# GAT layernorm kernel: closing arithmetic moved from Vector to GpSimd, Vector compares run one quad ahead, adjacency ring and score loads re-cut

A Trainium2 kernel in raw Bass, reviewed for correctness before it was run.

## The reference

~~~python
import numpy as np
import jax
import jax.numpy as jnp
def _softmax(x, axis=-1):
    return jax.nn.softmax(x, axis=axis)
def _gelu(x):
    return jax.nn.gelu(x, approximate=True)
def _silu(x):
    return jax.nn.silu(x)
def _sigmoid(x):
    return jax.nn.sigmoid(x)
def _layernorm(x, axis=-1, eps=1e-05):
    m = jnp.mean(x, axis=axis, keepdims=True)
    v = jnp.var(x, axis=axis, keepdims=True)
    return (x - m) / jnp.sqrt(v + eps)
def _scatter_add(tgt, idx, src, axis=0):
    return tgt.at[idx].add(src)
def _segment_sum(src, seg, n):
    return jax.ops.segment_sum(src, seg, n)
kernel_name = 'mk_adj_resnorm_d1_adj_r2_20b569'
def setup_inputs(seed: int=0):
    np.random.seed(seed)
    _w = jnp.asarray
    def _rec_inputs():
        import jax
        import jax.numpy as jnp
        _gk = jax.random.key(seed)
        x = 0.0002141 + 1 * jax.random.normal(jax.random.fold_in(_gk, 1), (8192, 128), jnp.float32)
        _a = jax.random.bernoulli(jax.random.fold_in(_gk, 2), 0.000976562, (8192, 8192))
        _a = jnp.logical_or(_a, jnp.swapaxes(_a, -1, -2))
        _a = jnp.logical_or(_a, jnp.eye(8192, dtype=bool))
        adj = _a.astype(jnp.int32)
        return (x, adj)
    x, adj = _rec_inputs()
    def _L0_gnn_setup():
        import jax, jax.numpy as jnp
        import numpy as np
        N, IN_DIM, OUT_DIM, K = (3072, 128, 32, 4)
        NEG_SLOPE = 0.2
        key = jax.random.key(seed)
        k1, k2, k3, k4 = jax.random.split(key, 4)
        h = jax.random.normal(k1, (N, IN_DIM), dtype=jnp.float32)
        adj = jax.random.randint(k2, (N, N), 0, 2, dtype=jnp.int32)
        W = jax.random.normal(k3, (OUT_DIM * K, IN_DIM), dtype=jnp.float32) * (1.414 / np.sqrt(IN_DIM))
        a = jax.random.normal(k4, (K, 2 * OUT_DIM), dtype=jnp.float32) * (1.414 / np.sqrt(OUT_DIM))
        return {'h': h, 'adj': adj, 'W': W, 'a': a}
    _L0_gnn_all = _L0_gnn_setup()
    _L0_gnn_in = {k: v for k, v in _L0_gnn_all.items() if k in ('W', 'a')}
    del _L0_gnn_all
    return {'x': x, 'adj': adj, 'L0_gnn_W': _L0_gnn_in['W'], 'L0_gnn_a': _L0_gnn_in['a']}
def reference(x, adj, L0_gnn_W, L0_gnn_a):
    import jax
    import jax.numpy as jnp
    def _L0_gnn_ref(h, adj, W, a):
        import jax, jax.numpy as jnp
        import numpy as np
        N, IN_DIM, OUT_DIM, K = (3072, 128, 32, 4)
        NEG_SLOPE = 0.2
        n = h.shape[0]
        Wh = (h @ W.T).reshape(n, K, OUT_DIM).transpose(1, 0, 2)
        a1 = a[:, :OUT_DIM]
        a2 = a[:, OUT_DIM:]
        score_src = jnp.einsum('knd,kd->kn', Wh, a1)[:, :, None]
        score_dst = jnp.einsum('knd,kd->kn', Wh, a2)[:, None, :]
        e = jax.nn.leaky_relu(score_src + score_dst, NEG_SLOPE)
        e = jnp.where((adj == 0)[None, :, :], -jnp.inf, e)
        alpha = jax.nn.softmax(e, axis=-1)
        alpha = jnp.nan_to_num(alpha, nan=0.0)
        h_prime = jnp.einsum('kij,kjd->kid', alpha, Wh)
        return h_prime.transpose(1, 0, 2).reshape(n, K * OUT_DIM)
    x = _layernorm(x + _L0_gnn_ref(x, adj, L0_gnn_W, L0_gnn_a), axis=-1)
    return x
_drawn_inputs = setup_inputs
def setup_inputs(seed=0):
    import zlib
    import numpy as np
    out = dict(_drawn_inputs(seed))
    spreads = {}
    factors = {}
    for name, (base, spread) in spreads.items():
        noise = np.random.default_rng([zlib.crc32(name.encode()), seed]).standard_normal(out[name].shape)
        drawn = base * np.exp(spread * noise) if base else spread * noise
        out[name] = jnp.asarray(drawn.astype(out[name].dtype))
    for name, factor in factors.items():
        out[name] = (out[name] * factor).astype(out[name].dtype)
    return out
~~~

## The kernel before

This version passed the check below.

~~~python
from contextlib import ExitStack
import concourse.bass as bass
from concourse import mybir
def gat_layernorm(nc, x, adj, W, a, out):
    fp32, bf16, fp16, i32 = mybir.dt.float32, mybir.dt.bfloat16, mybir.dt.float16, mybir.dt.int32
    u8, i8, fp8 = mybir.dt.uint8, mybir.dt.int8, mybir.dt.float8e4
    ALU = mybir.AluOpType
    ACT = mybir.ActivationFunctionType
    AX = mybir.AxisListType
    P = 128
    N, D_IN = x.shape
    HEADS, D_OUT = a.shape[0], a.shape[1] // 2
    D_ALL = HEADS * D_OUT
    SLOPE, EPS = 0.2, 1e-5
    STEEP = 2.0 ** 40
    EXPONENT_BITS = 0x7F800000
    TINY = 1e-37
    ONES = 0x01010101
    U, E = 2, 2
    IB = U * E
    ROWS = IB * P
    GROUPS = N // ROWS
    QUADS = N // ROWS
    JB = N // P
    XT = N // ROWS
    NA = 4
    N8 = 2
    NS = 4
    NL = 2
    WORDS = ROWS * IB // 4
    HC = D_OUT + 1
    BP, FP = 3, 2
    BC, FC = BP * HC, FP * HC
    CH = BC + FC
    CHUNKS = IB * HEADS
    PER_BANK = 512 // CH
    BANKS = -(-CHUNKS // PER_BANK)
    USED = PER_BANK * CH
    PC = D_ALL + 2 * HEADS
    TJ = 512 // (HEADS * HC)
    UNITS = -(-JB // TJ)
    NU = BANKS // 2
    NX = 4
    DVE_TILES = [(3, 3), (2, 3)]
    POOL_TILES = [(3, 2), (2, 2), (1, 2), (3, 1), (2, 1)]
    ACT_TILES = [(n, h) for n in range(IB) for h in range(HEADS) if (n, h) not in DVE_TILES + POOL_TILES]
    ctx = ExitStack()
    with ctx:
        def sb(name, shape, dt):
            return ctx.enter_context(nc.sbuf_tensor(name, shape, dt))
        def sem(name):
            return ctx.enter_context(nc.semaphore(name))
        G_words = sb("G", [P, JB, HEADS * BC], bf16)
        G = G_words[:, :, :].rearrange("p j (h s c) -> p j h s c", h=HEADS, s=BP)
        F = sb("F", [P, JB, HEADS, FP, HC], fp16)
        s_all = sb("s_all", [P, 2, HEADS, ROWS], fp32)
        adj_t = sb("adj_t", [P, NA, IB, ROWS], i32)
        edge = sb("edge", [P, N8, IB, ROWS], i8)
        step = sb("step", [P, NS, HEADS, WORDS], i32)
        rest = sb("rest", [P, NL, HEADS, WORDS], i32)
        xr = sb("xr", [P, 2, IB, D_IN], fp32)
        res, y = xr[:, 0], xr[:, 1]
        edge16 = edge[:, :, :, :].bitcast(bf16)
        step_u8, step_f8, rest_f8 = (
            t[:, :, :, :].bitcast(dt).rearrange("p n h (u i e) -> p n h u i e", u=U, e=E)
            for t, dt in ((step, u8), (step, fp8), (rest, fp8)))
        S_words = step[:, :, :, :].rearrange("p n h w -> p (n h w)").bitcast(fp32)
        w_sb, identf, proj = S_words[:, 0:D_IN], S_words[:, D_IN:D_IN + P], S_words[:, D_IN + P:D_IN + P + PC]
        a_blk = sb("a_blk", [P, 2 * HEADS], fp32)
        identb = sb("identb", [P, P], bf16)
        zeros = sb("zeros", [P, 2], bf16)
        a_col = sb("a_col", [P, 2], fp32)
        sd = sb("sd", [P, 2, JB, HEADS], fp32)
        d_steep, d_neg = sd[:, 0], sd[:, 1]
        x_sb = adj_t[:, :, :, :].rearrange("p n b r -> p (n b r)").bitcast(fp32).rearrange(
            "p (t b f) -> p t b f", t=XT, b=IB)
        Bv, Fv = (s_all[:, 1, h, 0:JB * HEADS].rearrange("p (j h) -> p j h", h=HEADS) for h in range(2))
        alpha = sb("alpha", [P, JB, HEADS], fp32)
        beta = sb("beta", [P, JB, HEADS], fp32)
        d_part = sb("d_part", [P, HEADS], fp32)
        d_max = sb("d_max", [P, HEADS], fp32)
        wh_part = sb("wh_part", [P, 2 * XT], fp32)
        wh_big = sb("wh_big", [P, 2], fp32)
        sigma = sb("sigma", [P, 2], fp32)
        late = sb("late", [P, CHUNKS * CH], fp32)
        xT = late[:, 0:NX * ROWS].rearrange("p (n r) -> p n r", n=NX)
        zs = late[:, 0:JB * HEADS].rearrange("p (j h) -> p j h", h=HEADS)
        left = late[:, JB * HEADS:JB * HEADS + NU * TJ * HEADS * HC].rearrange("p (n j h c) -> p n j h c", n=NU, h=HEADS, c=HC)
        s_rows = late[:, NX * ROWS:NX * ROWS + 2 * P].rearrange("p (n r) -> p n r", n=2)
        acc_sb = late[:, :].rearrange("p (k c) -> p k c", c=CH)
        rden = sb("rden", [P, IB, HEADS], fp32)
        stats = sb("stats", [P, IB, 6], fp32)
        mv = sb("mv", [P, IB, 2], fp32)
        rstd = sb("rstd", [P, IB], fp32)
        eps_t = sb("eps_t", [P, 1], fp32)
        shift = sb("shift", [P, IB], fp32)
        half_t = sb("half_t", [P, IB], fp32)
        Wh = G_words[:, :, :].bitcast(fp32)[:, :, 0:HEADS * HC].rearrange("p j (h c) -> p j h c", h=HEADS)
        bank = [ctx.enter_context(nc.psum_tensor(f"bank{n}", [P, 512], fp32)) for n in range(8)]
        acc, tr = bank[0:BANKS], bank[BANKS:8]
        wide_G, wide_F = ([acc[2 * n + k][:, 0:TJ * HEADS * HC].rearrange("p (j h c) -> p j h c", h=HEADS, c=HC)
                           for n in range(NU)] for k in range(2))
        edgeT16 = [t[:, :].bitcast(bf16).rearrange("p (u i) -> p u i", u=U) for t in tr]
        edgeT8 = [t[:, :].bitcast(i8).rearrange("p (u i e) -> p u i e", u=U, e=E) for t in tr]
        edgeT = [t[:, :].bitcast(i32).unsqueeze(1).to_broadcast([P, HEADS, WORDS]) for t in tr]
        sT = nc.dram_tensor("sT_scratch", [HEADS, N], fp32, kind="Internal").ap()
        x_v = x.rearrange("(t u p e) f -> t p u e f", u=U, p=P, e=E)
        o_v = out.rearrange("(t u p e) f -> t p u e f", u=U, p=P, e=E)
        adj_v = adj.rearrange("(g u p e) (q n) -> g q p u e n", u=U, p=P, e=E, n=ROWS)
        sT_v = sT.rearrange("h (t n) -> t h n", n=ROWS)
        sT_rows = sT.rearrange("h (n j p) -> n j h p", n=2, p=P)
        def blocks(t):
            return t.rearrange("p (u e) f -> p u e f", u=U)
        consts_set = sem("consts_set")
        w_loaded = sem("w_loaded")
        a_set = sem("a_set")
        x_loaded = [sem(f"x_loaded{n}") for n in range(XT)]
        xT_psum = sem("xT_psum")
        xT_copied = sem("xT_copied")
        wT_psum = sem("wT_psum")
        proj_set = sem("proj_set")
        wh_psum = sem("wh_psum")
        wh_copied = sem("wh_copied")
        sT_psum = sem("sT_psum")
        s_copied = sem("s_copied")
        s_stored = sem("s_stored")
        s_loaded = [sem(f"s_loaded{n}") for n in range(2)]
        d_part_set = sem("d_part_set")
        d_max_set = sem("d_max_set")
        args_set = sem("args_set")
        d_set = sem("d_set")
        exps_set = sem("exps_set")
        wide_set = sem("wide_set")
        G0_set = sem("G0_set")
        F0_set = sem("F0_set")
        left_set = sem("left_set")
        G1_set = sem("G1_set")
        G2_set = sem("G2_set")
        f_set = sem("f_set")
        adj_loaded = [sem(f"adj_loaded{n}") for n in range(NA)]
        edge_set = sem("edge_set")
        transposed = sem("transposed")
        act_compared = sem("act_compared")
        quad_past = sem("quad_past")
        pool_compared = sem("pool_compared")
        step_set = sem("step_set")
        rest_set = sem("rest_set")
        rest_done = sem("rest_done")
        acc_done = sem("acc_done")
        acc_act = sem("acc_act")
        res_loaded = sem("res_loaded")
        var_set = sem("var_set")
        rstd_set = sem("rstd_set")
        shift_set = sem("shift_set")
        y_set = sem("y_set")
        stored = sem("stored")
        dve_chain = sem("dve_chain")
        def chunks_of(b):
            return min(PER_BANK, CHUNKS - b * PER_BANK)
        def quad_no(g, q):
            return g * QUADS + q
        def unit(m):
            return slice(m * TJ, min(m * TJ + TJ, JB))
        def at(eng, n):
            return n if isinstance(n, int) else eng.snap(n)
        block = ctx.enter_context(nc.Block())
        LEAD = 4
        SCALED = 14
        def done(n):
            return n + LEAD
        @block.sync
        def _(sync):
            sync.sem_inc(stored, 16 * LEAD)
            sync.dma_start(w_sb, W[:, :]).then_inc(w_loaded, 16)
            for side in range(2):
                sync.dma_start(a_col[:, side:side + 1], a[:, side * D_OUT:(side + 1) * D_OUT].rearrange("h (c o) -> h c o", o=1)
                               ).then_inc(w_loaded, 16)
            for t in range(XT):
                sync.dma_start(blocks(x_sb[:, t]), x_v[t]).then_inc(x_loaded[t], 16)
            def load_s(g, n):
                src = sT_v[g].unsqueeze(0).to_broadcast([P, HEADS, ROWS])
                sync.dma_start(s_all[:, n], src).then_inc(s_loaded[n], 16)
            def load_adj(g, q):
                k = quad_no(g, q)
                if k < NA:
                    sync.wait_ge(xT_psum, (k + 1) * XT // NA)
                else:
                    sync.wait_ge(edge_set, k - NA + 1)
                for u in range(U):
                    sync.dma_start(adj_t[:, q % NA, u * E:(u + 1) * E], adj_v[g, q, :, u]).then_inc(adj_loaded[q % NA], 16)
            def store_rows(g):
                sync.wait_ge(y_set, done(g + 1))
                sync.dma_start(o_v[g], blocks(y)).then_inc(stored, 16)
            def load_rows(g):
                sync.dma_start(blocks(res), x_v[g]).then_inc(res_loaded, 16)
            for g in range(GROUPS):
                for q in range(QUADS):
                    load_adj(g, q)
                    if g == 0 and q + 1 == NA:
                        for n in range(2):
                            sync.wait_ge(s_copied, n + 1)
                            sync.dma_start(sT_rows[n], s_rows[:, n]).then_inc(s_stored, 16)
                        sync.wait_ge(s_stored, 32)
                        load_s(0, 0)
                    if q == 4 and g > 0:
                        if g > 1:
                            store_rows(g - 2)
                        load_rows(g - 1)
                    if q == 6 and g + 1 < GROUPS:
                        if g == 0:
                            sync.wait_ge(wide_set, UNITS)
                        else:
                            sync.wait_ge(rest_done, quad_no(g, 0))
                        load_s(g + 1, (g + 1) % 2)
            store_rows(GROUPS - 2)
            load_rows(GROUPS - 1)
            store_rows(GROUPS - 1)
            sync.wait_ge(stored, 16 * done(GROUPS))
        @block.gpsimd
        def _(pool):
            nc.gpsimd.memset(a_blk[:, :], 0.0)
            nc.gpsimd.memset(zeros[:, :], 0.0)
            nc.gpsimd.memset(eps_t[:, :], EPS)
            nc.gpsimd.memset(half_t[:, :], -0.5)
            nc.gpsimd.memset(Wh[:, :, :, D_OUT], 1.0)
            nc.gpsimd.memset(identb[:, :], 0.0)
            nc.gpsimd.memset(identf, 0.0).then_inc(consts_set, 1)
            pool.wait_ge(consts_set, 1)
            nc.gpsimd.affine_select(out=identb[:, :], in_=identb[:, :], compare_op=ALU.not_equal, fill=1.0,
                                    base=0, pattern=[[-1, P]], channel_multiplier=1).then_inc(consts_set, 1)
            nc.gpsimd.affine_select(out=identf, in_=identf, compare_op=ALU.not_equal, fill=1.0,
                                    base=0, pattern=[[-1, P]], channel_multiplier=1).then_inc(consts_set, 1)
            def take_edges(k):
                pool.wait_ge(adj_loaded[k % NA], 16 * U * (k // NA + 1))
                if k >= N8:
                    pool.wait_ge(transposed, k - N8 + 1)
                nc.gpsimd.tensor_scalar(edge[:, k % N8], adj_t[:, k % NA], 1.0, -1.0, ALU.min, ALU.max).then_inc(edge_set, 1)
            def inverse_deviation(g):
                pool.wait_ge(var_set, done(g + 1))
                nc.gpsimd.tensor_tensor(rstd[:, :], mv[:, :, 1], half_t[:, :], ALU.pow).then_inc(rstd_set, 1)
            for k in range(N8):
                take_edges(k)
            pool.wait_ge(d_part_set, 1)
            nc.gpsimd.partition_all_reduce(d_max[:, :], d_part[:, :], P, bass.bass_isa.ReduceOp.max).then_inc(d_max_set, 1)
            pool.wait_ge(d_part_set, 2)
            nc.gpsimd.partition_all_reduce(wh_big[:, 1:2], wh_big[:, 0:1], P, bass.bass_isa.ReduceOp.max).then_inc(d_max_set, 1)
            for m in range(UNITS):
                pool.wait_ge(G1_set, m + 1)
                blk = unit(m)
                nc.gpsimd.tensor_tensor(G[:, blk, :, 2, :], left[:, m % NU, 0:blk.stop - blk.start], G[:, blk, :, 1, :],
                                        ALU.subtract).then_inc(G2_set, 1)
            pool.wait_ge(d_set, 1)
            for g in range(GROUPS):
                if POOL_TILES:
                    pool.wait_ge(s_loaded[g % 2], 16 * (g // 2 + 1))
                for q in range(QUADS):
                    k = quad_no(g, q)
                    if k > 1:
                        pool.wait_ge(quad_past, k - 1)
                    if POOL_TILES:
                        if k >= NS:
                            pool.wait_ge(rest_done, k - NS + 1)
                        for n, h in POOL_TILES:
                            last = nc.gpsimd.tensor_scalar(step_u8[:, k % NS, h, n // E, :, n % E], s_all[:, g % 2, h],
                                                           STEEP, d_steep[:, q * IB + n, h:h + 1], ALU.mult, ALU.add)
                        last.then_inc(pool_compared, 1)
                    if k + N8 < GROUPS * QUADS:
                        take_edges(k + N8)
                    if q == 11 and g > 0:
                        inverse_deviation(g - 1)
            inverse_deviation(GROUPS - 1)
        @block.scalar
        def _(act):
            act.sem_inc(acc_act, BANKS + LEAD)
            act.sem_inc(y_set, LEAD)
            act.wait_ge(consts_set, 1)
            nc.scalar.activation(sigma[:, 0:1], eps_t[:, :], ACT.Exp)
            def copy_x(t):
                act.wait_ge(xT_psum, t + 1)
                if t >= NX:
                    act.wait_ge(wh_psum, t - NX + 1)
                nc.scalar.copy(xT[:, t % NX], tr[t % 2][:, :]).then_inc(xT_copied, 1)
            for t in range(XT):
                copy_x(t)
                if t == 1:
                    act.wait_ge(wT_psum, 1)
                    nc.scalar.copy(proj, acc[BANKS - 1][:, 0:PC]).then_inc(proj_set, 1)
            act.wait_ge(args_set, 1)
            nc.scalar.activation(Fv[:, :, :], Bv[:, :, :], ACT.Exp, scale=SLOPE).then_inc(exps_set, 1)
            act.wait_ge(exps_set, 1)
            nc.scalar.activation(Bv[:, :, :], Bv[:, :, :], ACT.Exp).then_inc(exps_set, 1)
            for n in range(2):
                act.wait_ge(sT_psum, n + 1)
                nc.scalar.copy(s_rows[:, n], tr[n][:, 0:P]).then_inc(s_copied, 1)
            act.wait_ge(args_set, 2)
            nc.scalar.activation(alpha[:, :, :], alpha[:, :, :], ACT.Exp)
            nc.scalar.activation(beta[:, :, :], beta[:, :, :], ACT.Exp).then_inc(exps_set, 1)
            def second_part(m):
                act.wait_ge(left_set, m + 1)
                blk = unit(m)
                nc.scalar.copy(G[:, blk, :, 1, :], left[:, m % NU, 0:blk.stop - blk.start]).then_inc(G1_set, 1)
            for m in range(UNITS):
                act.wait_ge(wide_set, m + 1)
                blk = unit(m)
                n = blk.stop - blk.start
                nc.scalar.copy(G[:, blk, :, 0, :], wide_G[m % NU][:, 0:n]).then_inc(G0_set, 1)
                nc.scalar.copy(F[:, blk, :, 0, :], wide_F[m % NU][:, 0:n]).then_inc(F0_set, 1)
                if m > 0:
                    second_part(m - 1)
            second_part(UNITS - 1)
            def take_sums(g):
                act.wait_ge(var_set, done(g))
                for b in range(BANKS):
                    n_ch = chunks_of(b)
                    act.wait_ge(acc_done, at(act, g * BANKS + b + 1))
                    nc.scalar.copy(late[:, b * USED:b * USED + n_ch * CH], acc[b][:, 0:n_ch * CH]).then_inc(acc_act, 1)
            def normalise(g):
                act.wait_ge(shift_set, g + 1)
                for b in range(IB):
                    last = nc.scalar.activation(y[:, b], y[:, b], ACT.Identity, scale=rstd[:, b:b + 1],
                                                bias=shift[:, b:b + 1])
                last.then_inc(y_set, 1)
            def group(g, n, first=False):
                act.wait_ge(s_loaded[n], 8 * (g + 2 - n))
                for q in range(QUADS):
                    if not first or q >= NS:
                        act.wait_ge(rest_done, at(act, quad_no(g, q) - NS + 1))
                    for b, h in ACT_TILES:
                        last = nc.scalar.activation(step_u8[:, q % NS, h, b // E, :, b % E], s_all[:, n, h], ACT.Sigmoid,
                                                    scale=STEEP, bias=d_steep[:, q * IB + b, h:h + 1])
                    last.then_inc(act_compared, 1)
                    if q == 1 and not first:
                        take_sums(g - 1)
                    if q == SCALED and not first:
                        normalise(g - 1)
            act.wait_ge(d_set, 1)
            group(0, 0, first=True)
            with act.Fori(0, GROUPS // 2 - 1) as u:
                g = 2 * u + 1
                group(g, 1)
                group(g + 1, 0)
            group(GROUPS - 1, 1)
            take_sums(GROUPS - 1)
            normalise(GROUPS - 1)
        @block.vector
        def _(dve):
            links = [0]
            def link(ins):
                links[0] += 1
                ins.then_inc(dve_chain, 1)
                return links[0]
            dve.sem_inc(var_set, LEAD)
            dve.wait_ge(consts_set, 1)
            dve.wait_ge(w_loaded, 48)
            for h in range(HEADS):
                rows = slice(h * D_OUT, (h + 1) * D_OUT)
                last = nc.vector.tensor_copy(a_blk[rows, :].rearrange("p (s h) -> p s h", s=2)[:, :, h], a_col[rows, :])
            last.then_inc(a_set, 1)
            for t in range(XT):
                dve.wait_ge(wh_psum, t + 1)
                for half in range(2):
                    src = acc[2 * (t % NU) + half][:, 0:2 * PC].rearrange("p (b c) -> p b c", b=2)
                    nc.vector.tensor_copy(Wh[:, t * IB + 2 * half:t * IB + 2 * half + 2, :, 0:D_OUT],
                                          src[:, :, 0:D_ALL].rearrange("p b (h c) -> p b h c", h=HEADS))
                    nc.vector.tensor_reduce(wh_part[:, 2 * t + half:2 * t + half + 1], src[:, :, 0:D_ALL], AX.XY,
                                            ALU.max, apply_absolute_value=True)
                    last = nc.vector.tensor_copy(sd[:, :, t * IB + 2 * half:t * IB + 2 * half + 2, :],
                                                 src[:, :, D_ALL:PC].rearrange("p b (s h) -> p s b h", s=2))
                last.then_inc(wh_copied, 1)
            dve.wait_ge(wh_copied, XT)
            s_c, d_c = sd[:, 0], sd[:, 1]
            dve.wait_ge(dve_chain, link(nc.vector.tensor_reduce(wh_big[:, 0:1], wh_part[:, :], AX.X, ALU.max)))
            nc.vector.tensor_reduce(d_part[:, :], d_c.rearrange("p j h -> p h j"), AX.X, ALU.max).then_inc(d_part_set, 1)
            nc.vector.tensor_scalar(wh_big[:, 0:1], wh_big[:, 0:1], 1.0, None, ALU.max).then_inc(d_part_set, 1)
            dve.wait_ge(d_max_set, 1)
            D_b = d_max[:, :].unsqueeze(1).to_broadcast([P, JB, HEADS])
            nc.vector.tensor_tensor(Bv[:, :, :], d_c, D_b, ALU.subtract).then_inc(args_set, 1)
            dve.wait_ge(dve_chain, link(nc.vector.tensor_tensor(alpha[:, :, :], s_c, D_b, ALU.add)))
            dve.wait_ge(dve_chain, link(nc.vector.scalar_tensor_tensor(
                beta[:, :, :], alpha[:, :, :], SLOPE, alpha[:, :, :], ALU.mult, ALU.max)))
            dve.wait_ge(dve_chain, link(nc.vector.tensor_tensor(zs, alpha[:, :, :], beta[:, :, :], ALU.subtract)))
            nc.vector.scalar_tensor_tensor(beta[:, :, :], alpha[:, :, :], SLOPE, beta[:, :, :], ALU.mult, ALU.subtract)
            dve.wait_ge(d_max_set, 2)
            dve.wait_ge(dve_chain, link(nc.vector.tensor_scalar(
                sigma[:, 0:1].bitcast(i32), wh_big[:, 1:2].bitcast(i32), EXPONENT_BITS, None, ALU.bitwise_and)))
            nc.vector.tensor_copy(alpha[:, :, :], zs).then_inc(args_set, 1)
            dve.wait_ge(dve_chain, link(nc.vector.tensor_scalar(sigma[:, 1:2], sigma[:, 0:1], 2.0 ** -14, None, ALU.mult)))
            dve.wait_ge(dve_chain, link(nc.vector.reciprocal(sigma[:, 0:1], sigma[:, 1:2])))
            dve.wait_ge(exps_set, 1)
            dve.wait_ge(dve_chain, link(nc.vector.tensor_scalar(Fv[:, :, :], Fv[:, :, :], sigma[:, 0:1], None, ALU.mult)))
            dve.wait_ge(exps_set, 2)
            def weigh(m):
                blk = unit(m)
                n = blk.stop - blk.start
                for v, to, freed in ((Bv, wide_G, G0_set), (Fv, wide_F, F0_set)):
                    if m >= NU:
                        dve.wait_ge(freed, m - NU + 1)
                        dve.wait_ge(left_set if freed is G0_set else f_set, m - NU + 1)
                    last = nc.vector.tensor_tensor(to[m % NU][:, 0:n], Wh[:, blk],
                                                   v[:, blk, :].unsqueeze(3).to_broadcast([P, n, HEADS, HC]), ALU.mult)
                last.then_inc(wide_set, 1)
            def leave(m):
                blk = unit(m)
                n = blk.stop - blk.start
                dve.wait_ge(G0_set, m + 1)
                if m >= NU:
                    dve.wait_ge(G2_set, m - NU + 1)
                nc.vector.tensor_tensor(left[:, m % NU, 0:n], wide_G[m % NU][:, 0:n], G[:, blk, :, 0, :],
                                        ALU.subtract).then_inc(left_set, 1)
                dve.wait_ge(F0_set, m + 1)
                nc.vector.tensor_tensor(F[:, blk, :, 1, :], wide_F[m % NU][:, 0:n], F[:, blk, :, 0, :],
                                        ALU.subtract).then_inc(f_set, 1)
            for m in range(UNITS):
                weigh(m)
                if m > 0:
                    leave(m - 1)
                if m == 1:
                    dve.wait_ge(sT_psum, 2)
                    dve.wait_ge(dve_chain, link(nc.vector.tensor_scalar(d_steep, d_neg, STEEP, None, ALU.mult)))
                    nc.vector.tensor_scalar(d_neg, d_neg, -1.0, None, ALU.mult).then_inc(d_set, 1)
                if m == 2:
                    dve.wait_ge(exps_set, 3)
                    nc.vector.tensor_scalar(beta[:, :, :], beta[:, :, :], sigma[:, 1:2], None, ALU.mult)
            leave(UNITS - 1)
            def take_step(g, q, n):
                nth = at(dve, quad_no(g, q) + 1)
                if q == 0:
                    dve.wait_ge(s_loaded[n], 8 * (g + 2 - n))
                dve.wait_ge(transposed, nth)
                for b, h in DVE_TILES:
                    nc.vector.scalar_tensor_tensor(step_u8[:, q % NS, h, b // E, :, b % E], s_all[:, n, h],
                                                   d_neg[:, q * IB + b, h:h + 1], edgeT8[q % 2][:, b // E, :, b % E],
                                                   ALU.is_ge, ALU.logical_and)
                dve.wait_ge(act_compared, nth)
                dve.wait_ge(pool_compared, nth)
                nc.vector.scalar_tensor_tensor(step[:, q % NS, 0:HEADS - 1], edgeT[q % 2][:, 0:HEADS - 1], ONES,
                                               step[:, q % NS, 0:HEADS - 1], ALU.bitwise_and, ALU.bitwise_and)
                nc.vector.scalar_tensor_tensor(step[:, q % NS, HEADS - 1, 0:WORDS // U], edgeT[q % 2][:, HEADS - 1, 0:WORDS // U],
                                               ONES, step[:, q % NS, HEADS - 1, 0:WORDS // U], ALU.bitwise_and, ALU.bitwise_and
                                               ).then_inc(step_set, 1)
            def take_rest(g, q, waits=True):
                nth = at(dve, quad_no(g, q) + 1)
                dve.wait_ge(step_set, nth)
                if waits:
                    dve.wait_ge(rest_done, at(dve, quad_no(g, q) - NL + 1))
                nc.vector.scalar_tensor_tensor(rest[:, q % NL], step[:, q % NS], ONES, edgeT[q % 2],
                                               ALU.bitwise_xor, ALU.bitwise_and).then_inc(rest_set, 1)
            CHAIN0, CHAIN_STEP = links[0], 10
            def finish(g):
                got = [0]
                def then(ins):
                    got[0] += 1
                    ins.then_inc(dve_chain, 1)
                def wait_last():
                    dve.wait_ge(dve_chain, CHAIN0 + g * CHAIN_STEP + got[0])
                rows = bass.ds(g * IB, IB)
                def per_row(v, width):
                    return v.rearrange("p b h -> p (b h)").unsqueeze(2).to_broadcast([P, CHUNKS, width])
                top, low = acc_sb[:, :, 0:HC], acc_sb[:, :, BC:BC + HC]
                dve.wait_ge(acc_act, done((g + 2) * BANKS))
                nc.vector.tensor_tensor(low, low, acc_sb[:, :, BC + HC:CH], ALU.add)
                then(nc.vector.tensor_tensor(top, top, acc_sb[:, :, HC:2 * HC], ALU.add))
                yield
                wait_last()
                nc.vector.tensor_tensor(low, low, per_row(beta[:, rows, :], HC), ALU.mult)
                then(nc.vector.tensor_tensor(top, top, acc_sb[:, :, 2 * HC:BC], ALU.add))
                yield
                wait_last()
                then(nc.vector.tensor_tensor(top, top, per_row(alpha[:, rows, :], HC), ALU.mult))
                yield
                wait_last()
                then(nc.vector.tensor_tensor(top, top, low, ALU.add))
                yield
                wait_last()
                then(nc.vector.tensor_scalar(rden[:, :, :], top[:, :, D_OUT].rearrange("p (b h) -> p b h", h=HEADS),
                                             TINY, None, ALU.max))
                wait_last()
                then(nc.vector.reciprocal(rden[:, :, :], rden[:, :, :]))
                yield
                wait_last()
                dve.wait_ge(stored, 16 * done(g))
                then(nc.vector.tensor_tensor(y.rearrange("p b (h c) -> p (b h) c", h=HEADS), top[:, :, 0:D_OUT],
                                             per_row(rden[:, :, :], D_OUT), ALU.mult))
                yield
                wait_last()
                dve.wait_ge(res_loaded, 16 * g + 16)
                then(nc.vector.tensor_tensor(y, y, res, ALU.add))
                yield
                wait_last()
                for b in range(IB):
                    last = nc.vector.bn_stats(stats[:, b], y[:, b])
                then(last)
                wait_last()
                yield
                for b in range(IB):
                    last = nc.vector.bn_aggr(mv[:, b], stats[:, b])
                last.then_inc(dve_chain, 1)
                got[0] += 1
                wait_last()
                nc.vector.tensor_scalar(mv[:, :, 1], mv[:, :, 1], EPS, None, ALU.add).then_inc(var_set, 1)
                for _ in range(2):
                    yield
                assert got[0] == CHAIN_STEP
                dve.wait_ge(rstd_set, g + 1)
                nc.vector.scalar_tensor_tensor(shift[:, :], mv[:, :, 0], -1.0, rstd[:, :], ALU.mult, ALU.mult
                                               ).then_inc(shift_set, 1)
            def group(g, n, first=False, last=False):
                closing = iter(()) if first else finish(g - 1)
                for q in range(QUADS):
                    take_step(g, q, n)
                    take_rest(g, q, waits=not first or q >= NL)
                    if q > 0:
                        next(closing, None)
                    dve.sem_inc(quad_past, 1)
                for _ in closing:
                    pass
            group(0, 0, first=True)
            with dve.Fori(0, GROUPS // 2 - 1) as u:
                g = 2 * u + 1
                group(g, 1)
                group(g + 1, 0)
            group(GROUPS - 1, 1, last=True)
            for _ in finish(GROUPS - 1):
                pass
        @block.tensor
        def _(pe):
            pe.wait_ge(consts_set, 3)
            def transpose_x(t):
                pe.wait_ge(x_loaded[t], 16)
                if t > 1:
                    pe.wait_ge(xT_copied, t - 1)
                for b in range(IB):
                    last = nc.tensor.transpose(tr[t % 2][:, b * P:(b + 1) * P], x_sb[:, t, b], identf)
                last.then_inc(xT_psum, 1)
            def project(t):
                pe.wait_ge(xT_copied, t + 1)
                if t >= NU:
                    pe.wait_ge(wh_copied, t - NU + 1)
                for b in range(IB):
                    last = nc.tensor.matmul(acc[2 * (t % NU) + b // 2][:, (b % 2) * PC:(b % 2 + 1) * PC],
                                            xT[:, t % NX, b * P:(b + 1) * P], proj, start=True, stop=True)
                last.then_inc(wh_psum, 1)
            transpose_x(0)
            transpose_x(1)
            pe.wait_ge(a_set, 1)
            pe.wait_ge(w_loaded, 48)
            nc.tensor.transpose(acc[BANKS - 1][:, 0:P], w_sb, identf)
            nc.tensor.matmul(acc[BANKS - 1][:, P:PC], w_sb, a_blk[:, :], start=True, stop=True).then_inc(wT_psum, 1)
            pe.wait_ge(proj_set, 1)
            for t in range(XT):
                project(t)
                if t + 2 < XT:
                    transpose_x(t + 2)
            pe.wait_ge(wh_copied, XT)
            pe.wait_ge(xT_copied, XT)
            for n in range(2):
                nc.tensor.transpose(tr[n][:, 0:P], sd[:, 0, n * JB // 2:(n + 1) * JB // 2, :].rearrange("p j h -> p (j h)"), identf
                                    ).then_inc(sT_psum, 1)
            def transpose_edges(q):
                for u in range(U):
                    for b in range(IB):
                        last = nc.tensor.transpose(edgeT16[q % 2][:, u, b * P:(b + 1) * P],
                                                   edge16[:, q % N8, b, u * P:(u + 1) * P], identb[:, :])
                last.then_inc(transposed, 1)
            def add_quad(q, matrix, values, width, first, before=None, after=None):
                for k in range(BANKS):
                    if before is not None:
                        before(k)
                    for c in range(k * PER_BANK, k * PER_BANK + chunks_of(k)):
                        b, h = c // HEADS, c % HEADS
                        col = c % PER_BANK * CH + first
                        for n in range(IB):
                            last = nc.tensor.matmul(acc[k][:, col:col + width],
                                                    matrix[:, h, n // E, b * P:(b + 1) * P, n % E],
                                                    values[:, q * IB + n, h].rearrange("p s c -> p (s c)"),
                                                    start=False, stop=False, skip_group_check=True)
                    if after is not None:
                        after(k)
                return last
            def open_bank(g, k):
                pe.wait_ge(acc_act, done(g * BANKS + k + 1))
                nc.tensor.matmul(acc[k][:, USED:USED + 2], identb[:, :], zeros[:, :], start=True, stop=False,
                                 skip_group_check=True)
            def close_bank(k):
                nc.tensor.matmul(acc[k][:, USED:USED + 2], identb[:, :], zeros[:, :], start=False, stop=True,
                                 skip_group_check=True).then_inc(acc_done, 1)
            def group(g):
                for q in range(QUADS):
                    k = quad_no(g, q)
                    pe.wait_ge(step_set, k + 1)
                    add_quad(q, step_f8[:, q % NS], G, BC, 0, before=(lambda b: open_bank(g, b)) if q == 0 else None)
                    pe.wait_ge(rest_set, k + 1)
                    if k + 2 < GROUPS * QUADS:
                        pe.wait_ge(edge_set, k + 3)
                        transpose_edges(q + 2)
                    add_quad(q, rest_f8[:, q % NL], F, FC, BC, after=close_bank if q + 1 == QUADS else None
                             ).then_inc(rest_done, 1)
            pe.wait_ge(s_copied, 2)
            for k in range(2):
                pe.wait_ge(edge_set, k + 1)
                transpose_edges(k)
            pe.wait_ge(G2_set, UNITS)
            pe.wait_ge(f_set, UNITS)
            for g in range(GROUPS):
                group(g)
_INS = ["x", "adj", "L0_gnn_W", "L0_gnn_a"]
def kernel(**inputs):
    import numpy as np
    import concourse.bacc as bacc
    from concourse.bass_utils import run_bass_kernel_spmd
    nc = bacc.Bacc("TRN2", target_bir_lowering=False, num_devices=1)
    arrays, args = {}, []
    for name in _INS:
        v = np.ascontiguousarray(inputs[name])
        arrays[f"in_{name}"] = v
        args.append(nc.dram_tensor(f"in_{name}", v.shape, mybir.dt.from_np(v.dtype), kind="ExternalInput").ap())
    shape = inputs["x"].shape
    args.append(nc.dram_tensor("out", shape, mybir.dt.float32, kind="ExternalOutput").ap())
    gat_layernorm(nc, *args)
    r = run_bass_kernel_spmd(nc, [arrays], core_ids=[0])
    return r.results[0]["out"]
~~~

## The change

The change relieves the Vector engine in the steady loop. The sums, scalings and residual add that close each row group move to GpSimd and are spread over quads 2 to 10 of the next group, with new semaphores `low_set`, `top_set`, `rden_set` and `sum_set` linking the steps. Vector compares its own tiles for the next quad before it forms the `rest` matrix of the current one, so it does not sit idle on fresh transposes. The adjacency ring uses two of the four places that `x_sb` needs, the per-group score load is split into one DMA per head, and the pacing semaphore `quad_past` is dropped.

~~~diff
--- before.py
+++ after.py
@@ -22,9 +22,9 @@
     GROUPS = N // ROWS
     QUADS = N // ROWS
     JB = N // P
     XT = N // ROWS
-    NA = 4
+    NA, NX_PLACES = 2, 4
     N8 = 2
     NS = 4
     NL = 2
     WORDS = ROWS * IB // 4
@@ -53,9 +53,9 @@
         G_words = sb("G", [P, JB, HEADS * BC], bf16)
         G = G_words[:, :, :].rearrange("p j (h s c) -> p j h s c", h=HEADS, s=BP)
         F = sb("F", [P, JB, HEADS, FP, HC], fp16)
         s_all = sb("s_all", [P, 2, HEADS, ROWS], fp32)
-        adj_t = sb("adj_t", [P, NA, IB, ROWS], i32)
+        adj_t = sb("adj_t", [P, NX_PLACES, IB, ROWS], i32)
         edge = sb("edge", [P, N8, IB, ROWS], i8)
         step = sb("step", [P, NS, HEADS, WORDS], i32)
         rest = sb("rest", [P, NL, HEADS, WORDS], i32)
         xr = sb("xr", [P, 2, IB, D_IN], fp32)
@@ -140,17 +140,21 @@
         adj_loaded = [sem(f"adj_loaded{n}") for n in range(NA)]
         edge_set = sem("edge_set")
         transposed = sem("transposed")
         act_compared = sem("act_compared")
-        quad_past = sem("quad_past")
         pool_compared = sem("pool_compared")
+        dve_compared = sem("dve_compared")
         step_set = sem("step_set")
         rest_set = sem("rest_set")
         rest_done = sem("rest_done")
         acc_done = sem("acc_done")
         acc_act = sem("acc_act")
         res_loaded = sem("res_loaded")
         var_set = sem("var_set")
+        low_set = sem("low_set")
+        top_set = sem("top_set")
+        rden_set = sem("rden_set")
+        sum_set = sem("sum_set")
         rstd_set = sem("rstd_set")
         shift_set = sem("shift_set")
         y_set = sem("y_set")
         stored = sem("stored")
@@ -164,9 +168,11 @@
         def at(eng, n):
             return n if isinstance(n, int) else eng.snap(n)
         block = ctx.enter_context(nc.Block())
         LEAD = 4
-        SCALED = 14
+        CLOSING = (2, 3, 4, 5, 6, 7, 9, 10)
+        S_QUADS = (6, 8, 10, 12)
+        SCALED = 15
         def done(n):
             return n + LEAD
         @block.sync
         def _(sync):
@@ -176,15 +182,15 @@
                 sync.dma_start(a_col[:, side:side + 1], a[:, side * D_OUT:(side + 1) * D_OUT].rearrange("h (c o) -> h c o", o=1)
                                ).then_inc(w_loaded, 16)
             for t in range(XT):
                 sync.dma_start(blocks(x_sb[:, t]), x_v[t]).then_inc(x_loaded[t], 16)
-            def load_s(g, n):
-                src = sT_v[g].unsqueeze(0).to_broadcast([P, HEADS, ROWS])
-                sync.dma_start(s_all[:, n], src).then_inc(s_loaded[n], 16)
+            def load_s(g, n, h):
+                src = sT_v[g, h:h + 1].unsqueeze(0).to_broadcast([P, 1, ROWS])
+                sync.dma_start(s_all[:, n, h:h + 1], src).then_inc(s_loaded[n], 16)
             def load_adj(g, q):
                 k = quad_no(g, q)
                 if k < NA:
-                    sync.wait_ge(xT_psum, (k + 1) * XT // NA)
+                    sync.wait_ge(xT_psum, (k + 1) * XT // NX_PLACES)
                 else:
                     sync.wait_ge(edge_set, k - NA + 1)
                 for u in range(U):
                     sync.dma_start(adj_t[:, q % NA, u * E:(u + 1) * E], adj_v[g, q, :, u]).then_inc(adj_loaded[q % NA], 16)
@@ -200,19 +206,20 @@
                         for n in range(2):
                             sync.wait_ge(s_copied, n + 1)
                             sync.dma_start(sT_rows[n], s_rows[:, n]).then_inc(s_stored, 16)
                         sync.wait_ge(s_stored, 32)
-                        load_s(0, 0)
+                        for h in range(HEADS):
+                            load_s(0, 0, h)
                     if q == 4 and g > 0:
                         if g > 1:
                             store_rows(g - 2)
                         load_rows(g - 1)
-                    if q == 6 and g + 1 < GROUPS:
+                    if q in S_QUADS and g + 1 < GROUPS:
                         if g == 0:
                             sync.wait_ge(wide_set, UNITS)
                         else:
                             sync.wait_ge(rest_done, quad_no(g, 0))
-                        load_s(g + 1, (g + 1) % 2)
+                        load_s(g + 1, (g + 1) % 2, S_QUADS.index(q))
             store_rows(GROUPS - 2)
             load_rows(GROUPS - 1)
             store_rows(GROUPS - 1)
             sync.wait_ge(stored, 16 * done(GROUPS))
@@ -234,8 +241,40 @@
                 pool.wait_ge(adj_loaded[k % NA], 16 * U * (k // NA + 1))
                 if k >= N8:
                     pool.wait_ge(transposed, k - N8 + 1)
                 nc.gpsimd.tensor_scalar(edge[:, k % N8], adj_t[:, k % NA], 1.0, -1.0, ALU.min, ALU.max).then_inc(edge_set, 1)
+            def close(g, part):
+                top, low = acc_sb[:, :, 0:HC], acc_sb[:, :, BC:BC + HC]
+                def per_row(v, width):
+                    return v.rearrange("p b h -> p (b h)").unsqueeze(2).to_broadcast([P, CHUNKS, width])
+                rows = slice(g * IB, (g + 1) * IB)
+                if part == 0:
+                    pool.wait_ge(acc_act, done((g + 2) * BANKS))
+                    nc.gpsimd.tensor_tensor(low, low, acc_sb[:, :, BC + HC:CH], ALU.add).then_inc(low_set, 1)
+                elif part == 1:
+                    nc.gpsimd.tensor_tensor(top, top, acc_sb[:, :, HC:2 * HC], ALU.add).then_inc(top_set, 1)
+                elif part == 2:
+                    pool.wait_ge(low_set, 2 * g + 1)
+                    nc.gpsimd.tensor_tensor(low, low, per_row(beta[:, rows, :], HC), ALU.mult).then_inc(low_set, 1)
+                elif part == 3:
+                    pool.wait_ge(top_set, 4 * g + 1)
+                    nc.gpsimd.tensor_tensor(top, top, acc_sb[:, :, 2 * HC:BC], ALU.add).then_inc(top_set, 1)
+                elif part == 4:
+                    pool.wait_ge(top_set, 4 * g + 2)
+                    nc.gpsimd.tensor_tensor(top, top, per_row(alpha[:, rows, :], HC), ALU.mult).then_inc(top_set, 1)
+                elif part == 5:
+                    pool.wait_ge(top_set, 4 * g + 3)
+                    pool.wait_ge(low_set, 2 * g + 2)
+                    nc.gpsimd.tensor_tensor(top, top, low, ALU.add).then_inc(top_set, 1)
+                elif part == 6:
+                    pool.wait_ge(rden_set, g + 1)
+                    pool.wait_ge(stored, 16 * done(g))
+                    nc.gpsimd.tensor_tensor(y.rearrange("p b (h c) -> p (b h) c", h=HEADS), top[:, :, 0:D_OUT],
+                                            per_row(rden[:, :, :], D_OUT), ALU.mult).then_inc(sum_set, 1)
+                else:
+                    pool.wait_ge(sum_set, 2 * g + 1)
+                    pool.wait_ge(res_loaded, 16 * g + 16)
+                    nc.gpsimd.tensor_tensor(y, y, res, ALU.add).then_inc(sum_set, 1)
             def inverse_deviation(g):
                 pool.wait_ge(var_set, done(g + 1))
                 nc.gpsimd.tensor_tensor(rstd[:, :], mv[:, :, 1], half_t[:, :], ALU.pow).then_inc(rstd_set, 1)
             for k in range(N8):
@@ -251,13 +290,11 @@
                                         ALU.subtract).then_inc(G2_set, 1)
             pool.wait_ge(d_set, 1)
             for g in range(GROUPS):
                 if POOL_TILES:
-                    pool.wait_ge(s_loaded[g % 2], 16 * (g // 2 + 1))
+                    pool.wait_ge(s_loaded[g % 2], 16 * HEADS * (g // 2 + 1))
                 for q in range(QUADS):
                     k = quad_no(g, q)
-                    if k > 1:
-                        pool.wait_ge(quad_past, k - 1)
                     if POOL_TILES:
                         if k >= NS:
                             pool.wait_ge(rest_done, k - NS + 1)
                         for n, h in POOL_TILES:
@@ -265,10 +302,14 @@
                                                            STEEP, d_steep[:, q * IB + n, h:h + 1], ALU.mult, ALU.add)
                         last.then_inc(pool_compared, 1)
                     if k + N8 < GROUPS * QUADS:
                         take_edges(k + N8)
-                    if q == 11 and g > 0:
+                    if q in CLOSING and g > 0:
+                        close(g - 1, CLOSING.index(q))
+                    if q == 13 and g > 0:
                         inverse_deviation(g - 1)
+            for part in range(len(CLOSING)):
+                close(GROUPS - 1, part)
             inverse_deviation(GROUPS - 1)
         @block.scalar
         def _(act):
             act.sem_inc(acc_act, BANKS + LEAD)
@@ -320,9 +361,9 @@
                     last = nc.scalar.activation(y[:, b], y[:, b], ACT.Identity, scale=rstd[:, b:b + 1],
                                                 bias=shift[:, b:b + 1])
                 last.then_inc(y_set, 1)
             def group(g, n, first=False):
-                act.wait_ge(s_loaded[n], 8 * (g + 2 - n))
+                act.wait_ge(s_loaded[n], 8 * HEADS * (g + 2 - n))
                 for q in range(QUADS):
                     if not first or q >= NS:
                         act.wait_ge(rest_done, at(act, quad_no(g, q) - NS + 1))
                     for b, h in ACT_TILES:
@@ -421,73 +462,51 @@
                 if m == 2:
                     dve.wait_ge(exps_set, 3)
                     nc.vector.tensor_scalar(beta[:, :, :], beta[:, :, :], sigma[:, 1:2], None, ALU.mult)
             leave(UNITS - 1)
-            def take_step(g, q, n):
+            def compare(g, q, n):
+                if q == 0:
+                    dve.wait_ge(s_loaded[n], 8 * HEADS * (g + 2 - n))
+                dve.wait_ge(transposed, at(dve, quad_no(g, q) + 1))
+                for b, h in DVE_TILES:
+                    last = nc.vector.scalar_tensor_tensor(step_u8[:, q % NS, h, b // E, :, b % E], s_all[:, n, h],
+                                                          d_neg[:, q * IB + b, h:h + 1], edgeT8[q % 2][:, b // E, :, b % E],
+                                                          ALU.is_ge, ALU.logical_and)
+                last.then_inc(dve_compared, 1)
+            def take_step(g, q):
                 nth = at(dve, quad_no(g, q) + 1)
-                if q == 0:
-                    dve.wait_ge(s_loaded[n], 8 * (g + 2 - n))
-                dve.wait_ge(transposed, nth)
-                for b, h in DVE_TILES:
-                    nc.vector.scalar_tensor_tensor(step_u8[:, q % NS, h, b // E, :, b % E], s_all[:, n, h],
-                                                   d_neg[:, q * IB + b, h:h + 1], edgeT8[q % 2][:, b // E, :, b % E],
-                                                   ALU.is_ge, ALU.logical_and)
+                dve.wait_ge(dve_compared, nth)
                 dve.wait_ge(act_compared, nth)
                 dve.wait_ge(pool_compared, nth)
-                nc.vector.scalar_tensor_tensor(step[:, q % NS, 0:HEADS - 1], edgeT[q % 2][:, 0:HEADS - 1], ONES,
-                                               step[:, q % NS, 0:HEADS - 1], ALU.bitwise_and, ALU.bitwise_and)
-                nc.vector.scalar_tensor_tensor(step[:, q % NS, HEADS - 1, 0:WORDS // U], edgeT[q % 2][:, HEADS - 1, 0:WORDS // U],
-                                               ONES, step[:, q % NS, HEADS - 1, 0:WORDS // U], ALU.bitwise_and, ALU.bitwise_and
-                                               ).then_inc(step_set, 1)
+                for part in ((slice(HEADS - 1, HEADS), slice(0, WORDS // U)), (slice(0, HEADS - 1), slice(0, WORDS))):
+                    last = nc.vector.scalar_tensor_tensor(step[:, q % NS, part[0], part[1]], edgeT[q % 2][:, part[0], part[1]],
+                                                          ONES, step[:, q % NS, part[0], part[1]],
+                                                          ALU.bitwise_and, ALU.bitwise_and)
+                last.then_inc(step_set, 1)
             def take_rest(g, q, waits=True):
                 nth = at(dve, quad_no(g, q) + 1)
                 dve.wait_ge(step_set, nth)
                 if waits:
                     dve.wait_ge(rest_done, at(dve, quad_no(g, q) - NL + 1))
                 nc.vector.scalar_tensor_tensor(rest[:, q % NL], step[:, q % NS], ONES, edgeT[q % 2],
                                                ALU.bitwise_xor, ALU.bitwise_and).then_inc(rest_set, 1)
-            CHAIN0, CHAIN_STEP = links[0], 10
+            CHAIN0, CHAIN_STEP = links[0], 3
             def finish(g):
                 got = [0]
                 def then(ins):
                     got[0] += 1
                     ins.then_inc(dve_chain, 1)
                 def wait_last():
                     dve.wait_ge(dve_chain, CHAIN0 + g * CHAIN_STEP + got[0])
-                rows = bass.ds(g * IB, IB)
-                def per_row(v, width):
-                    return v.rearrange("p b h -> p (b h)").unsqueeze(2).to_broadcast([P, CHUNKS, width])
-                top, low = acc_sb[:, :, 0:HC], acc_sb[:, :, BC:BC + HC]
-                dve.wait_ge(acc_act, done((g + 2) * BANKS))
-                nc.vector.tensor_tensor(low, low, acc_sb[:, :, BC + HC:CH], ALU.add)
-                then(nc.vector.tensor_tensor(top, top, acc_sb[:, :, HC:2 * HC], ALU.add))
-                yield
-                wait_last()
-                nc.vector.tensor_tensor(low, low, per_row(beta[:, rows, :], HC), ALU.mult)
-                then(nc.vector.tensor_tensor(top, top, acc_sb[:, :, 2 * HC:BC], ALU.add))
-                yield
-                wait_last()
-                then(nc.vector.tensor_tensor(top, top, per_row(alpha[:, rows, :], HC), ALU.mult))
-                yield
-                wait_last()
-                then(nc.vector.tensor_tensor(top, top, low, ALU.add))
-                yield
-                wait_last()
+                top = acc_sb[:, :, 0:HC]
+                dve.wait_ge(top_set, 4 * g + 4)
                 then(nc.vector.tensor_scalar(rden[:, :, :], top[:, :, D_OUT].rearrange("p (b h) -> p b h", h=HEADS),
                                              TINY, None, ALU.max))
                 wait_last()
-                then(nc.vector.reciprocal(rden[:, :, :], rden[:, :, :]))
-                yield
-                wait_last()
-                dve.wait_ge(stored, 16 * done(g))
-                then(nc.vector.tensor_tensor(y.rearrange("p b (h c) -> p (b h) c", h=HEADS), top[:, :, 0:D_OUT],
-                                             per_row(rden[:, :, :], D_OUT), ALU.mult))
-                yield
-                wait_last()
-                dve.wait_ge(res_loaded, 16 * g + 16)
-                then(nc.vector.tensor_tensor(y, y, res, ALU.add))
-                yield
-                wait_last()
+                nc.vector.reciprocal(rden[:, :, :], rden[:, :, :]).then_inc(rden_set, 1)
+                for _ in range(3):
+                    yield
+                dve.wait_ge(sum_set, 2 * g + 2)
                 for b in range(IB):
                     last = nc.vector.bn_stats(stats[:, b], y[:, b])
                 then(last)
                 wait_last()
@@ -497,24 +516,28 @@
                 last.then_inc(dve_chain, 1)
                 got[0] += 1
                 wait_last()
                 nc.vector.tensor_scalar(mv[:, :, 1], mv[:, :, 1], EPS, None, ALU.add).then_inc(var_set, 1)
-                for _ in range(2):
+                assert got[0] == CHAIN_STEP
+                for _ in range(1):
                     yield
-                assert got[0] == CHAIN_STEP
                 dve.wait_ge(rstd_set, g + 1)
                 nc.vector.scalar_tensor_tensor(shift[:, :], mv[:, :, 0], -1.0, rstd[:, :], ALU.mult, ALU.mult
                                                ).then_inc(shift_set, 1)
             def group(g, n, first=False, last=False):
                 closing = iter(()) if first else finish(g - 1)
                 for q in range(QUADS):
-                    take_step(g, q, n)
+                    take_step(g, q)
+                    if q + 1 < QUADS:
+                        compare(g, q + 1, n)
+                    elif not last:
+                        compare(g + 1, 0, 1 - n)
                     take_rest(g, q, waits=not first or q >= NL)
-                    if q > 0:
+                    if q >= 8:
                         next(closing, None)
-                    dve.sem_inc(quad_past, 1)
                 for _ in closing:
                     pass
+            compare(0, 0, 0)
             group(0, 0, first=True)
             with dve.Fori(0, GROUPS // 2 - 1) as u:
                 g = 2 * u + 1
                 group(g, 1)
~~~

## The check

The check is the build for the chip, then a run in the instruction-level simulator with its race detector on. The run must end, and the outputs must be finite and agree with the reference within bounds. The ways it can end:

A. it passes
B. a data race: two accesses to the same memory (SBUF, PSUM or DRAM) that nothing orders, a PSUM bank conflict among them
C. a semaphore race: a wait that different increments can meet, or an increment or clear that is not ordered with a wait and can change what the wait sees
D. deadlock or hang: instructions wait on each other for ever, whether the build finds the cycle, the simulator stops, or the run times out
E. NaN or inf turns up in an output or on the way
F. wrong values: finite, but they differ from the reference by more than the check allows
G. a read of memory that was never written or still holds another tile's data, or an access out of bounds
H. the build refuses the kernel: no space, an operand or instruction that the hardware rules do not allow, or a check of the builder such as low-precision accumulation
I. the chip stops the program with an error

## The review, before the run

Sizes: 16 groups of 16 quads, BANKS 6, NS 4, NL 2, CHUNKS 16, CH 165. Below, k is the global quad, g the current group and f = g-1 the group being closed.

**Early compare.** `compare(k+1)` runs between `take_step(k)` and `take_rest(k)` and waits for `transposed` >= k+2.
- PE makes that transpose in its iteration k-1, after `rest_set` >= k. `take_rest(k-1)` supplies that count, and it is already past, so there is no cycle.
- The compare writes slot (k+1)%4, last used by quad k-3. The same wait proves the step matmuls through quad k-1 and `take_rest(k-1)` complete.
- PE refills `tr[k%2]` only after `rest_set` >= k+1. By then `compare(k)`, `take_step(k)` and `take_rest(k)` have read it, so no PSUM bank is shared in time.
- The two Vector tiles are head 3, u=1. The head 3 AND covers only `0:WORDS // U`, so they are not masked again. `dve_compared` rises once per compare, and the last group skips the extra one.

**Score loads.** Four DMAs of 16 make 64 per group.
- Vector and Scalar wait for `8 * HEADS * (g + 2 - n)`: 64 for groups 0 and 1, 512 for group 15. Pool's `16 * HEADS * (g // 2 + 1)` agrees.
- Every wait asks for the full total, as the Trainium skill's "DMA: Bandwidth & Descriptors" requires.
- Reuse waits for `rest_done` >= 16g, after every reader of group g-1. `compare(g+1, 0, 1-n)` needs the loads issued by sync quad 12, whose own wait is `edge_set` >= 16g+11. No cycle.

**Adjacency ring.** `adj_t` keeps four places, so `x_sb` still fits.
- The first loads wait for `xT_psum` 4 and 8, matching x tiles 0–3 and 4–7.
- Later loads wait for `edge_set` >= k-1, which frees place k%2. `adj_loaded` ends at 4096, the exact final wait.
- Sync stops at g=0, q=1 for `s_copied`. Pool needs only edges 0 and 1 before its reductions, and both are already requested.

**Closing chain on Pool.** Consecutive Pool instructions are not a barrier (the Trainium skill, "GPSIMD Engine Reference"), so each reuse needs a wait.
- Part 0 waits for `acc_act` >= 6g+16 when closing g. Initial 10 plus 6(g+1) matches.
- `low` waits 2g+1, then 2g+2. `top` waits 4g+1, 4g+2, 4g+3. Part 6 reads `top` through `rden_set`, which follows Vector's wait for 4g+4. Part 7 waits for `sum_set` 2g+1, and Vector's `bn_stats` waits for 2g+2.
- `take_sums` overwrites `late` only after the previous group's `var_set`, which follows both closing adds.
- `y` is rewritten after `stored`. `res` is reloaded after `store_rows` waits for `y_set`, which follows `sum_set` through `shift_set`.
- `alpha` and `beta` reach Pool through the step/`acc_done`/`acc_act` path.
- `rden`, `mv`, `rstd` and `shift` are each ordered through that chain.

**Schedule against deadlock.**
- Pool parts 0–5 run at quads 2–7, and Vector takes `top_set` at quad 8.
- Pool parts 6 and 7 run at quads 9 and 10, and Vector takes `sum_set` at quad 11.
- `var_set` comes at Vector quad 12, `inverse_deviation` at Pool quad 13, `shift` at Vector quad 13 after `take_rest`, and `normalise` at Scalar quad 15.
- At quad 13 Pool first needs the transpose of quad 13, made in PE iteration 11, and `rest_done` through quad 9. Both precede Vector's wait.
- Sync's `store_rows(g-2)` at (g,4) needs `normalise(g-2)` from (g-1,15).
- The tail balances: `acc_act` 106, `top_set` 64, `sum_set` 32, `var_set` 20.

**Dropped `quad_past`.** Pool's step writes remain guarded by `rest_done` >= k-3, which covers PE and `take_rest(k-4)`. Its edge writes are guarded by `transposed`. Only pacing is lost.

**Chain count.** `finish` makes three `dve_chain` increments, equal to `CHAIN_STEP`.

**Build and numerics.** Pool touches SBUF only, in fp32, in the old arithmetic order. Broadcast shapes are unchanged, and the static `rows` slice replaces a dynamic one.

The least trusted place is the Pool/Vector handshake across `rden_set`, `sum_set` and `rstd_set`, since both engines also feed every quad. Worked through, each wait points to an earlier quad or an earlier step.

Chances: A 87, B 4, C 1, D 3, E 0.5, F 1.5, G 0.5, H 2, I 0.5.
Forecast: A.

## The result

The version passed the check. It also gave the right result on a Trainium2 chip.

## Why

The run passed with the race detector on, and a chip gave the right result. No earlier try or run with a part left out is shown, so what follows comes from counting in the code. Every slip named below is not run.

**Vector and Pool waiting on each other.** This is the riskiest place, because each engine also feeds every quad.
- While group f closes inside group f+1, Pool issues part 5 in quad 7. Vector waits for it in quad 8 with `dve.wait_ge(top_set, 4 * g + 4)`.
- By then Vector has passed `dve.wait_ge(pool_compared, nth)` for quad 8. Pool sends that count after part 5, so Pool is already beyond it.
- The same holds for part 7 in Pool quad 10 against Vector's `sum_set` wait in quad 11.
- In the other direction, Vector gives `rden_set` in quad 8 and Pool waits in quad 9. Vector gives `var_set` in quad 12 and Pool waits in quad 13.
- For `rstd_set` both engines are in quad 13. Before `inverse_deviation`, Pool's `take_edges` for quad 15 needs the transpose of quad 13. PE makes that in its iteration 11, after the `rest` matrix of quad 11, which Vector has long since supplied.

A slip here would be to leave the old `if q == 11` on `inverse_deviation`. Pool would then wait in quad 11 for the `var_set` that Vector sends in quad 12. Vector could not get there, because its `take_step` for quad 12 waits for the `pool_compared` that Pool sends only in its own quad 12.

**Compare one quad ahead.** `compare` has no `rest_done` wait of its own. It relies on `dve.wait_ge(transposed, at(dve, quad_no(g, q) + 1))`.
- For quad k+1 the transpose comes in PE iteration k-1, after the step matmuls of that iteration. The slot's last user, quad k-3, is therefore finished.
- PE refills `tr[k % 2]` only after `pe.wait_ge(rest_set, k + 1)`, which follows the last read of that bank.
- Compares number 1 + 16*15 + 15 = 256, one per `take_step`.

With `NS` at 2, the slot for quad k+1 would be that of quad k-1, whose `rest` matmuls this wait does not cover. Those read `rest`, and the step matmuls and the `rest_set` of quad k-1 precede the transpose, so this wait would still cover the slot, with no quad to spare. With 4 it is wide.

**Closing chain on Pool.**
- Part 0 waits for 6g+16 on `acc_act`, which is the starting 10 plus 6(g+1).
- `top_set` rises four times a group and `low_set` twice, as the waits assume.
- `late` is refilled only after `act.wait_ge(var_set, done(g))`, which follows `bn_stats` and so both Pool writes of `y`.
- `y` is reused only after `pool.wait_ge(stored, 16 * done(g))`. The same wait also keeps `rstd` and `shift` from being rewritten before `normalise` has read them.

**Adjacency ring.** `adj_t` keeps `NX_PLACES` places because `x_sb` lies in it, and 4*4*512 words hold 16 tiles of 512. Sizing it by `NA` would have halved `x_sb`. Loads beyond the first two wait for `edge_set` >= k-1, which frees place k%2. No two quads are in flight on one `adj_loaded` semaphore.

**Score loads.** Four DMAs add 64 per group, and every reader waits for whole multiples of 64. Leaving `HEADS` out of the wait would have let a reader start after 16 of the 64 in groups 0 and 1, and before any of its own load in later groups.

**Dropped `quad_past`.** Pool's step slots are still held by `rest_done` >= k-3, and its edge slots by `transposed`.

The evidence does not settle which of the Pool waits are strictly needed, or whether the change is faster.

## On a chip

A simulator pass leaves open how the engines' real timing falls: Pool now does more SBUF work beside Vector, and the Trainium skill, "SBUF — State Buffer", says the two share a port pair as an exclusive lock, which changes timing and not results. Here the chip also gave the right result. It is not shown how many runs that covers.

## The review in hindsight

The forecast of A was right. The deciding step was "Schedule against deadlock", which set each Pool part beside the Vector quad that waits for it and traced the tightest meeting, quad 13, back to PE iteration 11. The claim that the early compare's `transposed` wait also frees the step slot was another useful step, since `compare` has no `rest_done` wait of its own.

One premise goes further than the page it cites: "Consecutive Pool instructions are not a barrier (the Trainium skill, "GPSIMD Engine Reference"), so each reuse needs a wait." That page warns about reading partitions that a different core wrote. The closing operations take every operand from the same partitions they write, so that warning does not by itself demand those waits; nothing here shows that they could be left out either. The waits are in the code anyway, so the verdict is unaffected.

For a group closed inside a later one, two of the handshakes, `top_set` and `sum_set`, are also covered by another wait on Vector. Vector's `pool_compared` wait in quads 8 and 11 already shows that Pool has finished parts 5 and 7.

## What to carry to other kernels

When work moves from one engine to another that also feeds it every trip, write down the trip in which each signal is given and the trip in which it is awaited, in both directions, and check that the giver needs nothing the waiter sends later. When a step is moved a trip earlier, find which existing wait now frees its buffer and count how far back that wait reaches. When one DMA is split into several on one semaphore, multiply every wait, and when a ring shrinks, check what else lives in its memory.
